# Pair products for the first three sample tiles now pass through a DRAM scratch tensor into the MLP list layout, with matching weights, new semaphores and a reordered engine schedule

A Trainium2 kernel in raw Bass, reviewed for correctness before it was run.

## The reference

~~~python
import numpy as np
import jax
import jax.numpy as jnp
def _softmax(x, axis=-1):
    return jax.nn.softmax(x, axis=axis)
def _gelu(x):
    return jax.nn.gelu(x, approximate=True)
def _silu(x):
    return jax.nn.silu(x)
def _sigmoid(x):
    return jax.nn.sigmoid(x)
def _layernorm(x, axis=-1, eps=1e-05):
    m = jnp.mean(x, axis=axis, keepdims=True)
    v = jnp.var(x, axis=axis, keepdims=True)
    return (x - m) / jnp.sqrt(v + eps)
def _scatter_add(tgt, idx, src, axis=0):
    return tgt.at[idx].add(src)
def _segment_sum(src, seg, n):
    return jax.ops.segment_sum(src, seg, n)
kernel_name = 'mk_dlrm_tower_d1_rec_r8_cd48e0'
def setup_inputs(seed: int=0):
    np.random.seed(seed)
    _w = jnp.asarray
    def _rec_inputs():
        import jax
        import jax.numpy as jnp
        _tk = jax.random.key(seed)
        ids = jnp.stack([jax.random.randint(jax.random.fold_in(_tk, 200 + f), (512,), 0, v, jnp.int32) for f, v in enumerate([12500, 125000, 1250, 1000, 1250, 12500, 1000, 1000, 12500, 1250, 1250, 12500, 1250, 1000, 1000, 1000, 1250, 1000, 12500, 12500, 1250, 12500, 1250, 12500, 1000, 1250])], axis=1)
        tbl_0 = 0.05 * jax.random.normal(jax.random.fold_in(_tk, 500 + 0), (12500, 128), jnp.float32)
        tbl_1 = 0.05 * jax.random.normal(jax.random.fold_in(_tk, 500 + 1), (125000, 128), jnp.float32)
        tbl_2 = 0.05 * jax.random.normal(jax.random.fold_in(_tk, 500 + 2), (1250, 128), jnp.float32)
        tbl_3 = 0.05 * jax.random.normal(jax.random.fold_in(_tk, 500 + 3), (1000, 128), jnp.float32)
        tbl_4 = 0.05 * jax.random.normal(jax.random.fold_in(_tk, 500 + 4), (1250, 128), jnp.float32)
        tbl_5 = 0.05 * jax.random.normal(jax.random.fold_in(_tk, 500 + 5), (12500, 128), jnp.float32)
        tbl_6 = 0.05 * jax.random.normal(jax.random.fold_in(_tk, 500 + 6), (1000, 128), jnp.float32)
        tbl_7 = 0.05 * jax.random.normal(jax.random.fold_in(_tk, 500 + 7), (1000, 128), jnp.float32)
        tbl_8 = 0.05 * jax.random.normal(jax.random.fold_in(_tk, 500 + 8), (12500, 128), jnp.float32)
        tbl_9 = 0.05 * jax.random.normal(jax.random.fold_in(_tk, 500 + 9), (1250, 128), jnp.float32)
        tbl_10 = 0.05 * jax.random.normal(jax.random.fold_in(_tk, 500 + 10), (1250, 128), jnp.float32)
        tbl_11 = 0.05 * jax.random.normal(jax.random.fold_in(_tk, 500 + 11), (12500, 128), jnp.float32)
        tbl_12 = 0.05 * jax.random.normal(jax.random.fold_in(_tk, 500 + 12), (1250, 128), jnp.float32)
        tbl_13 = 0.05 * jax.random.normal(jax.random.fold_in(_tk, 500 + 13), (1000, 128), jnp.float32)
        tbl_14 = 0.05 * jax.random.normal(jax.random.fold_in(_tk, 500 + 14), (1000, 128), jnp.float32)
        tbl_15 = 0.05 * jax.random.normal(jax.random.fold_in(_tk, 500 + 15), (1000, 128), jnp.float32)
        tbl_16 = 0.05 * jax.random.normal(jax.random.fold_in(_tk, 500 + 16), (1250, 128), jnp.float32)
        tbl_17 = 0.05 * jax.random.normal(jax.random.fold_in(_tk, 500 + 17), (1000, 128), jnp.float32)
        tbl_18 = 0.05 * jax.random.normal(jax.random.fold_in(_tk, 500 + 18), (12500, 128), jnp.float32)
        tbl_19 = 0.05 * jax.random.normal(jax.random.fold_in(_tk, 500 + 19), (12500, 128), jnp.float32)
        tbl_20 = 0.05 * jax.random.normal(jax.random.fold_in(_tk, 500 + 20), (1250, 128), jnp.float32)
        tbl_21 = 0.05 * jax.random.normal(jax.random.fold_in(_tk, 500 + 21), (12500, 128), jnp.float32)
        tbl_22 = 0.05 * jax.random.normal(jax.random.fold_in(_tk, 500 + 22), (1250, 128), jnp.float32)
        tbl_23 = 0.05 * jax.random.normal(jax.random.fold_in(_tk, 500 + 23), (12500, 128), jnp.float32)
        tbl_24 = 0.05 * jax.random.normal(jax.random.fold_in(_tk, 500 + 24), (1000, 128), jnp.float32)
        tbl_25 = 0.05 * jax.random.normal(jax.random.fold_in(_tk, 500 + 25), (1250, 128), jnp.float32)
        _rk = jax.random.fold_in(_tk, 7)
        r_dense_features = -0.000520686 + 1.00062 * jax.random.normal(jax.random.fold_in(_rk, 101), (512, 128), jnp.float32)
        W_top1 = 0.0405887 * jax.random.normal(jax.random.fold_in(_tk, 801), (607, 512), jnp.float32)
        W_top2 = 0.0441942 * jax.random.normal(jax.random.fold_in(_tk, 802), (512, 256), jnp.float32)
        W_top3 = 0.0625 * jax.random.normal(jax.random.fold_in(_tk, 803), (256, 1), jnp.float32)
        b_top1 = jnp.zeros((512,), jnp.float32)
        b_top2 = jnp.zeros((256,), jnp.float32)
        return (r_dense_features, ids, tbl_0, tbl_1, tbl_2, tbl_3, tbl_4, tbl_5, tbl_6, tbl_7, tbl_8, tbl_9, tbl_10, tbl_11, tbl_12, tbl_13, tbl_14, tbl_15, tbl_16, tbl_17, tbl_18, tbl_19, tbl_20, tbl_21, tbl_22, tbl_23, tbl_24, tbl_25, W_top1, b_top1, W_top2, b_top2, W_top3)
    r_dense_features, ids, tbl_0, tbl_1, tbl_2, tbl_3, tbl_4, tbl_5, tbl_6, tbl_7, tbl_8, tbl_9, tbl_10, tbl_11, tbl_12, tbl_13, tbl_14, tbl_15, tbl_16, tbl_17, tbl_18, tbl_19, tbl_20, tbl_21, tbl_22, tbl_23, tbl_24, tbl_25, W_top1, b_top1, W_top2, b_top2, W_top3 = _rec_inputs()
    def _L0_rec_setup():
        import jax, jax.numpy as jnp
        import numpy as np
        B, F, D = (2048, 26, 128)
        key = jax.random.key(seed)
        k1, k2 = jax.random.split(key)
        dense_features = jax.random.normal(k1, (B, D), dtype=jnp.float32)
        sparse_values = jax.random.normal(k2, (B, F, D), dtype=jnp.float32)
        return {'dense_features': dense_features, 'sparse_values': sparse_values}
    _L0_rec_all = _L0_rec_setup()
    _L0_rec_in = {k: v for k, v in _L0_rec_all.items() if k in ()}
    del _L0_rec_all
    return {'r_dense_features': r_dense_features, 'ids': ids, 'tbl_0': tbl_0, 'tbl_1': tbl_1, 'tbl_2': tbl_2, 'tbl_3': tbl_3, 'tbl_4': tbl_4, 'tbl_5': tbl_5, 'tbl_6': tbl_6, 'tbl_7': tbl_7, 'tbl_8': tbl_8, 'tbl_9': tbl_9, 'tbl_10': tbl_10, 'tbl_11': tbl_11, 'tbl_12': tbl_12, 'tbl_13': tbl_13, 'tbl_14': tbl_14, 'tbl_15': tbl_15, 'tbl_16': tbl_16, 'tbl_17': tbl_17, 'tbl_18': tbl_18, 'tbl_19': tbl_19, 'tbl_20': tbl_20, 'tbl_21': tbl_21, 'tbl_22': tbl_22, 'tbl_23': tbl_23, 'tbl_24': tbl_24, 'tbl_25': tbl_25, 'W_top1': W_top1, 'b_top1': b_top1, 'W_top2': W_top2, 'b_top2': b_top2, 'W_top3': W_top3}
def reference(r_dense_features, ids, tbl_0, tbl_1, tbl_2, tbl_3, tbl_4, tbl_5, tbl_6, tbl_7, tbl_8, tbl_9, tbl_10, tbl_11, tbl_12, tbl_13, tbl_14, tbl_15, tbl_16, tbl_17, tbl_18, tbl_19, tbl_20, tbl_21, tbl_22, tbl_23, tbl_24, tbl_25, W_top1, b_top1, W_top2, b_top2, W_top3):
    import jax
    import jax.numpy as jnp
    def _L0_rec_ref(dense_features, sparse_values):
        import jax, jax.numpy as jnp
        import numpy as np
        B, F, D = (2048, 26, 128)
        sd = jnp.einsum('bfd,bd->bf', sparse_values, dense_features)
        ss = jnp.einsum('bfd,bgd->bfg', sparse_values, sparse_values)
        iu, ju = jnp.triu_indices(F, k=1)
        pairs = ss[:, iu, ju]
        return jnp.concatenate([dense_features, sd, pairs], axis=1)
    e = jnp.stack([tbl_0[ids[:, 0]], tbl_1[ids[:, 1]], tbl_2[ids[:, 2]], tbl_3[ids[:, 3]], tbl_4[ids[:, 4]], tbl_5[ids[:, 5]], tbl_6[ids[:, 6]], tbl_7[ids[:, 7]], tbl_8[ids[:, 8]], tbl_9[ids[:, 9]], tbl_10[ids[:, 10]], tbl_11[ids[:, 11]], tbl_12[ids[:, 12]], tbl_13[ids[:, 13]], tbl_14[ids[:, 14]], tbl_15[ids[:, 15]], tbl_16[ids[:, 16]], tbl_17[ids[:, 17]], tbl_18[ids[:, 18]], tbl_19[ids[:, 19]], tbl_20[ids[:, 20]], tbl_21[ids[:, 21]], tbl_22[ids[:, 22]], tbl_23[ids[:, 23]], tbl_24[ids[:, 24]], tbl_25[ids[:, 25]]], axis=1)
    z = _L0_rec_ref(r_dense_features, e)
    z = z.reshape(z.shape[0], -1)
    h = jnp.concatenate([z, r_dense_features], axis=1)
    h = jnp.maximum(h @ W_top1 + b_top1, 0.0)
    h = jnp.maximum(h @ W_top2 + b_top2, 0.0)
    y = h @ W_top3
    return y
_drawn_inputs = setup_inputs
def setup_inputs(seed=0):
    import zlib
    import numpy as np
    out = dict(_drawn_inputs(seed))
    spreads = {'b_top1': (0.0, 0.1), 'b_top2': (0.0, 0.1)}
    factors = {}
    for name, (base, spread) in spreads.items():
        noise = np.random.default_rng([zlib.crc32(name.encode()), seed]).standard_normal(out[name].shape)
        drawn = base * np.exp(spread * noise) if base else spread * noise
        out[name] = jnp.asarray(drawn.astype(out[name].dtype))
    for name, factor in factors.items():
        out[name] = (out[name] * factor).astype(out[name].dtype)
    return out
~~~

## The kernel before

This version passed the check below.

~~~python
from contextlib import ExitStack
import concourse.bass as bass
import numpy as np
from concourse import mybir
ALU = mybir.AluOpType
ACT = mybir.ActivationFunctionType
F32 = mybir.dt.float32
BF16 = mybir.dt.bfloat16
F16 = mybir.dt.float16
I32 = mybir.dt.int32
U32 = mybir.dt.uint32
P = 128
D = 128
BATCH = 512
TILES = BATCH // P
N_TABLES = 26
HOT_TABLES = [3, 6, 7, 13, 14, 15]
GATHERED = [t for t in range(N_TABLES) if t not in HOT_TABLES]
N_HOT = len(HOT_TABLES)
N_GATHERED = len(GATHERED)
SLOTS = N_TABLES + 1
FIRST_GATHERED = 1 + N_HOT
SLOT_FEATURE = [0] + [1 + t for t in HOT_TABLES] + [1 + t for t in GATHERED]
HOT_ROWS = 1000
HOT_CHUNKS = 8
HOT_PARTS = HOT_ROWS // HOT_CHUNKS
SIDE = SLOTS - 1
QUADS = 4
QUAD = 32
GROUPS = P // QUADS
UNITS = 2
UNIT_GROUPS = GROUPS // UNITS
PAIR_CHUNKS = -(-SIDE // QUADS)
TRI_ROWS = SIDE * (SIDE + 1) // 2
TRI_CHUNKS = -(-TRI_ROWS // P)
LAST = TILES - 1
TRI_DMAS = SIDE + TRI_CHUNKS - 1
LAST_ROWS = (SIDE - QUADS * (PAIR_CHUNKS - 1)) * QUAD
QUAD_CHUNKS = [len(range(k, SIDE, QUADS)) for k in range(QUADS)]
H1, H2 = 512, 256
H1_TILES, H2_TILES = H1 // P, H2 // P
SET = 4
SETS = N_GATHERED // SET
assert N_GATHERED % SET == 0
ORDER = (
    [("hot", 0), ("turn", 0, 0), ("hot", 1), ("turn", 0, 1), ("hot", 2), ("turn", 0, 2), ("hot", 3),
     ("turn", 0, 3), ("hot", 4), ("turn", 0, 4), ("hot", 5), ("turn", 1, 0), ("turn", 1, 1), ("turn", 1, 2),
     ("gram", 0, 0), ("turn", 1, 3), ("gram", 0, 1), ("turn", 1, 4), ("gram", 1, 0), ("mlp1", 0),
     ("gram", 1, 1), ("mlp2", 0), ("turn", 2, 0), ("mlp3", 0), ("mlp1", 1), ("turn", 2, 1), ("turn", 2, 2),
     ("mlp2", 1), ("turn", 2, 3), ("mlp3", 1), ("turn", 2, 4), ("gram", 2, 0), ("gram", 2, 1),
     ("turn", 3, 0), ("turn", 3, 1), ("mlp1", 2), ("turn", 3, 2), ("mlp2", 2), ("turn", 3, 3), ("mlp3", 2),
     ("turn", 3, 4), ("gram", 3, 0), ("gram", 3, 1), ("mlp1", 3), ("mlp2", 3), ("mlp3", 3)]
)
def pair_row(a, b):
    a, b = min(a, b), max(a, b)
    return D + a * (SLOTS - 1) - a * (a - 1) // 2 + (b - a - 1)
def tri_runs():
    for right in range(SIDE):
        left = 0
        while left <= right:
            chunk, at = divmod(right * (right + 1) // 2 + left, P)
            n = min(right + 1 - left, P - at)
            yield right, left, n, chunk, at
            left += n
def build(nc, dense_t, ids, hot_ids, tables, hot_tables, w1_pairs, w1_tri, w1_dense, w2, w3, b1, b2, ident, hot_row, y):
    with ExitStack() as ctx:
        def sb(name, shape, dt):
            return ctx.enter_context(nc.sbuf_tensor(name, shape, dt))
        def psum(name, shape, dt=F32):
            return ctx.enter_context(nc.psum_tensor(name, shape, dt))
        def sem(name):
            return ctx.enter_context(nc.semaphore(name))
        vec = sb("vec", [P, BATCH, SLOTS], F32)
        rows = sb("rows", [P, 2, N_GATHERED, D], F32)
        ids_sb = sb("ids_sb", [P, TILES, N_GATHERED], I32)
        hot_ids_sb = sb("hot_ids_sb", [HOT_PARTS, 2, BATCH], I32)
        hot_ids_f = sb("hot_ids_f", [HOT_PARTS, 2, BATCH], F16)
        one_hot = sb("one_hot", [HOT_PARTS, 2, HOT_CHUNKS, BATCH], BF16)
        table = sb("table", [HOT_PARTS, 3, HOT_CHUNKS * D], F32)
        rest1 = sb("rest1", [HOT_PARTS, 2, HOT_CHUNKS * D], F32)
        rest2 = sb("rest2", [HOT_PARTS, 2, HOT_CHUNKS * D], F32)
        gram_sb = sb("gram_sb", [SIDE, 2, SIDE, P], F32)
        tri = sb("tri", [P, 2, TRI_CHUNKS, P], F32)
        pair = sb("pair", [P, PAIR_CHUNKS, P], F32)
        dense_sb = sb("dense_sb", [P, BATCH], F32)
        w1p = sb("w1p", [P, PAIR_CHUNKS, H1], F32)
        w1t = sb("w1t", [P, TRI_CHUNKS, H1], F32)
        w1d = sb("w1d", [P, 2, H1], F32)
        w1s = w1d[:, 0, :]
        w2_sb = sb("w2_sb", [P, H1_TILES, H2], F32)
        small = sb("small", [P, H2_TILES + H1_TILES + H2_TILES], F32)
        w3_sb = small[:, 0:H2_TILES]
        b1_sb = small[:, H2_TILES:H2_TILES + H1_TILES]
        b2_sb = small[:, H2_TILES + H1_TILES:]
        ident_sb = sb("ident_sb", [P, P], F32)
        hot_row_sb = sb("hot_row_sb", [P, HOT_CHUNKS], F32)
        h1_sb = sb("h1_sb", [P, 2, H1_TILES, P], F32)
        h2_sb = sb("h2_sb", [P, 2, H2_TILES, P], F32)
        y_sb = sb("y_sb", [1, BATCH], F32)
        turn_ps = psum("turn_ps", [P, 2, SET, P])
        hot_ps = psum("hot_ps", [P, BATCH])
        gram_ps = psum("gram_ps", [P, 2, 512])
        h1_ps = psum("h1_ps", [P, 2, 512])
        h2_ps = psum("h2_ps", [P, 512])
        ids_in = sem("ids_in")
        hot_ids_in = [sem(f"hot_ids_in{i}") for i in range(N_HOT)]
        table_in = [sem(f"table_in{i}") for i in range(N_HOT)]
        hot_row_in = sem("hot_row_in")
        ident_in = sem("ident_in")
        dense_in = sem("dense_in")
        w1d_in = sem("w1d_in")
        w1p_in = sem("w1p_in")
        w1t_in = sem("w1t_in")
        tri_in = [sem(f"tri_in{i}") for i in range(2)]
        mlp_in = sem("mlp_in")
        rows_in = [[sem(f"rows_in{t}_{q}") for q in range(SETS)] for t in range(TILES)]
        zeroed = sem("zeroed")
        dense_set = sem("dense_set")
        w1_summed = sem("w1_summed")
        ids_cast = sem("ids_cast")
        hot_ready = sem("hot_ready")
        rest1_ready = sem("rest1_ready")
        rest2_ready = sem("rest2_ready")
        hot_done = sem("hot_done")
        hot_out = sem("hot_out")
        turn_done = sem("turn_done")
        turn_out = sem("turn_out")
        gram_done = sem("gram_done")
        act_pairs = sem("act_pairs")
        dve_pairs = sem("dve_pairs")
        mlp1_done = sem("mlp1_done")
        act_h1 = sem("act_h1")
        dve_h1 = sem("dve_h1")
        mlp2_done = sem("mlp2_done")
        act_h2 = sem("act_h2")
        dve_h2 = sem("dve_h2")
        mlp3_done = sem("mlp3_done")
        y_set = sem("y_set")
        y_stored = sem("y_stored")
        def sample_slots(t):
            return vec[:, t * P:(t + 1) * P, :].rearrange("d (j g) s -> d j g s", j=QUADS)
        def h1_tile(m):
            return h1_ps[:, m // 2, (m % 2) * P:(m % 2 + 1) * P]
        def h2_tile(m):
            return (h2_ps, hot_ps)[m][:, 0:P]
        def gram_slot(t, u):
            return (t * UNITS + u) % 2
        def pair_copy(copy, t, u, j, k):
            n = QUAD_CHUNKS[k]
            src = gram_ps[QUAD * j:QUAD * j + SIDE, gram_slot(t, u), 0:UNIT_GROUPS * SIDE]
            src = src.rearrange("f (g r) -> f r g", r=SIDE)[:, k:SIDE:QUADS, :]
            at = j * GROUPS + u * UNIT_GROUPS
            return copy(pair[QUAD * k:QUAD * k + SIDE, 0:n, at:at + UNIT_GROUPS], src)
        def gram_copy(copy, t, u, j):
            src = gram_ps[QUAD * j:QUAD * j + SIDE, gram_slot(t, u), 0:UNIT_GROUPS * SIDE]
            at = j * GROUPS + u * UNIT_GROUPS
            return copy(gram_sb[:, t % 2, :, at:at + UNIT_GROUPS], src.rearrange("f (g r) -> f r g", r=SIDE))
        def tri_total(t):
            return 16 * TRI_DMAS * (t // 2 + 1)
        block = ctx.enter_context(nc.Block())
        @block.sync
        def _(sp):
            sp.dma_start(ids_sb[:, :, :], ids).then_inc(ids_in, 16)
            for i in range(N_HOT):
                if i >= 2:
                    sp.wait_ge(ids_cast, i - 1)
                sp.dma_start(hot_ids_sb[:, i % 2, :], hot_ids[i].partition_broadcast(HOT_PARTS)
                             ).then_inc(hot_ids_in[i], 16)
                if i >= 3:
                    sp.wait_ge(hot_done, i - 2)
                    sp.wait_ge(rest1_ready, i - 2)
                sp.dma_start(table[:, i % 3, :], hot_tables[i].rearrange("(p c) d -> p (c d)", c=HOT_CHUNKS)
                             ).then_inc(table_in[i], 16)
                if i == 2:
                    sp.dma_start(dense_sb[:, :], dense_t).then_inc(dense_in, 16)
                    sp.dma_start(w1d[:, :, :], w1_dense).then_inc(w1d_in, 16)
                    sp.dma_start(w1t[:, :, :], w1_tri).then_inc(w1t_in, 16)
                    sp.dma_start(w2_sb[:, :, :], w2.rearrange("(c p) m -> p c m", p=P)).then_inc(mlp_in, 16)
                    sp.dma_start(small[:, 0:H2_TILES], w3).then_inc(mlp_in, 16)
                    sp.dma_start(small[:, H2_TILES:H2_TILES + H1_TILES], b1).then_inc(mlp_in, 16)
                    sp.dma_start(small[:, H2_TILES + H1_TILES:], b2).then_inc(mlp_in, 16)
            sp.dma_start(w1p[:, :, :], w1_pairs).then_inc(w1p_in, 16)
            for t in range(LAST):
                sp.wait_ge(act_pairs, UNITS * (t + 1))
                sp.wait_ge(dve_pairs, UNITS * (t + 1))
                if t >= 2:
                    sp.wait_ge(mlp1_done, t - 1)
                for right, left, n, chunk, at in tri_runs():
                    sp.dma_start(tri[at:at + n, t % 2, chunk, :], gram_sb[left:left + n, t % 2, right, :]
                                 ).then_inc(tri_in[t % 2], 16)
            sp.wait_ge(y_set, TILES)
            sp.dma_start(y, y_sb[:, :]).then_inc(y_stored, 16)
            sp.wait_ge(y_stored, 16)
        @block.gpsimd
        def _(pool):
            pool.wait_ge(ids_in, 16)
            for t in range(TILES):
                for n in range(N_GATHERED):
                    if t >= 2 and n % SET == 0:
                        pool.wait_ge(turn_done, (t - 2) * SETS + n // SET + 1)
                    pool.indirect_dma_start(
                        rows[:, t % 2, n, :], None, tables[n],
                        bass.IndirectOffsetOnAxis(ids_sb[:, t, n:n + 1].bitcast(U32), 0),
                    ).then_inc(rows_in[t][n // SET], 16)
        @block.tensor
        def _(pe):
            def hot(i):
                pe.wait_ge(table_in[i], 16)
                if i:
                    pe.wait_ge(hot_out, i)
                parts = [table[:, i % 3], rest1[:, i % 2], rest2[:, i % 2]]
                ready = [None, rest1_ready, rest2_ready]
                for n in range(3):
                    if ready[n] is not None:
                        pe.wait_ge(ready[n], i + 1)
                    high = parts[n].bitcast(BF16).rearrange("p (c d h) -> p c d h", d=D, h=2)[:, :, :, 1]
                    for c in range(HOT_CHUNKS):
                        if n == 0:
                            pe.wait_ge(hot_ready, i * HOT_CHUNKS + c + 1)
                        mm = pe.matmul(hot_ps[:, :], high[:, c, :], one_hot[:, i % 2, c, :],
                                       start=(n == 0 and c == 0), stop=(n == 2 and c == HOT_CHUNKS - 1))
                mm.then_inc(hot_done, 1)
            def turn(t, q):
                at = t * SETS + q
                if at == 0:
                    pe.wait_ge(ident_in, 16)
                pe.wait_ge(rows_in[t][q], 16 * SET)
                if at >= 2:
                    pe.wait_ge(turn_out, at - 1)
                for n in range(SET):
                    mm = pe.transpose(turn_ps[:, at % 2, n, :], rows[:, t % 2, q * SET + n, :], ident_sb[:, :])
                mm.then_inc(turn_done, 1)
            def gram(t, u):
                at = t * UNITS + u
                pe.wait_ge(turn_out, (t + 1) * SETS)
                pe.wait_ge(hot_out, N_HOT)
                pe.wait_ge(dense_set, 1)
                if at >= 2:
                    pe.wait_ge(act_pairs, at - 1)
                    pe.wait_ge(dve_pairs, at - 1)
                of = sample_slots(t)
                for g in range(UNIT_GROUPS):
                    for j in range(QUADS):
                        own = of[:, j, u * UNIT_GROUPS + g, :]
                        mm = pe.matmul(gram_ps[QUAD * j:QUAD * j + SIDE, at % 2, g * SIDE:(g + 1) * SIDE],
                                       own[:, 0:SIDE], own[:, 1:SLOTS], start=True, stop=True)
                mm.then_inc(gram_done, 1)
            def mlp1(t):
                if t == 0:
                    pe.wait_ge(w1_summed, 1)
                    pe.wait_ge(w1t_in, 16)
                else:
                    pe.wait_ge(act_h1, t)
                    pe.wait_ge(dve_h1, t)
                if t < LAST:
                    pe.wait_ge(tri_in[t % 2], tri_total(t))
                    chunks, weight, value, last_rows = TRI_CHUNKS, w1t, tri[:, t % 2], TRI_ROWS - P * (TRI_CHUNKS - 1)
                else:
                    pe.wait_ge(w1p_in, 16)
                    pe.wait_ge(act_pairs, UNITS * (t + 1))
                    pe.wait_ge(dve_pairs, UNITS * (t + 1))
                    chunks, weight, value, last_rows = PAIR_CHUNKS, w1p, pair, LAST_ROWS
                for m in range(H1_TILES):
                    cols = slice(m * P, (m + 1) * P)
                    pe.matmul(h1_tile(m), w1s[:, cols], dense_sb[:, t * P:(t + 1) * P], start=True, stop=False)
                    for c in range(chunks):
                        k = P if c < chunks - 1 else last_rows
                        mm = pe.matmul(h1_tile(m), weight[0:k, c, cols], value[0:k, c, :],
                                       start=False, stop=(c == chunks - 1))
                mm.then_inc(mlp1_done, 1)
            def mlp2(t):
                if t == 0:
                    pe.wait_ge(mlp_in, 64)
                else:
                    pe.wait_ge(act_h2, t)
                    pe.wait_ge(dve_h2, t)
                    pe.wait_ge(y_set, t)
                pe.wait_ge(act_h1, t + 1)
                pe.wait_ge(dve_h1, t + 1)
                for m in range(H2_TILES):
                    for c in range(H1_TILES):
                        mm = pe.matmul(h2_tile(m), w2_sb[:, c, m * P:(m + 1) * P],
                                       h1_sb[:, t % 2, c, :], start=(c == 0), stop=(c == H1_TILES - 1))
                mm.then_inc(mlp2_done, 1)
            def mlp3(t):
                pe.wait_ge(act_h2, t + 1)
                pe.wait_ge(dve_h2, t + 1)
                if t:
                    pe.wait_ge(y_set, t)
                for c in range(H2_TILES):
                    mm = pe.matmul(h2_ps[0:1, P:2 * P], w3_sb[:, c:c + 1], h2_sb[:, t % 2, c, :],
                                   start=(c == 0), stop=(c == H2_TILES - 1))
                mm.then_inc(mlp3_done, 1)
            steps = {"hot": hot, "turn": turn, "gram": gram, "mlp1": mlp1, "mlp2": mlp2, "mlp3": mlp3}
            for name, *args in ORDER:
                steps[name](*args)
        @block.scalar
        def _(act):
            act.dma_start(hot_row_sb[:, :], hot_row).then_inc(hot_row_in, 16)
            act.dma_start(ident_sb[:, :], ident).then_inc(ident_in, 16)
            def hot(i):
                act.wait_ge(hot_done, i + 1)
                act.copy(vec[:, :, 1 + i], hot_ps[:, :]).then_inc(hot_out, 1)
            def turn(t, q):
                at = t * SETS + q
                slot = FIRST_GATHERED + q * SET
                act.wait_ge(turn_done, at + 1)
                act.copy(vec[:, t * P:(t + 1) * P, slot:slot + SET],
                         turn_ps[:, at % 2, :, :].rearrange("d n b -> d b n")).then_inc(turn_out, 1)
            def gram(t, u):
                at = t * UNITS + u
                act.wait_ge(gram_done, at + 1)
                if t < LAST and t >= 2:
                    act.wait_ge(tri_in[t % 2], tri_total(t - 2))
                if t == LAST:
                    act.wait_ge(zeroed, 1)
                for j in (0, 1):
                    if t < LAST:
                        last = gram_copy(act.copy, t, u, j)
                    else:
                        for k in range(QUADS):
                            last = pair_copy(act.copy, t, u, j, k)
                last.then_inc(act_pairs, 1)
            def mlp1(t):
                act.wait_ge(mlp1_done, t + 1)
                if t == 0:
                    act.wait_ge(mlp_in, 64)
                if t >= 2:
                    act.wait_ge(mlp2_done, t - 1)
                for m in (0, 1):
                    last = act.activation(h1_sb[:, t % 2, m, :], h1_tile(m), ACT.Relu, bias=b1_sb[:, m:m + 1])
                last.then_inc(act_h1, 1)
            def mlp2(t):
                act.wait_ge(mlp2_done, t + 1)
                if t >= 2:
                    act.wait_ge(mlp3_done, t - 1)
                act.activation(h2_sb[:, t % 2, 0, :], h2_tile(0), ACT.Relu, bias=b2_sb[:, 0:1]).then_inc(act_h2, 1)
            def mlp3(t):
                act.wait_ge(mlp3_done, t + 1)
                act.copy(y_sb[:, t * P:(t + 1) * P], h2_ps[0:1, P:2 * P]).then_inc(y_set, 1)
            steps = {"hot": hot, "turn": turn, "gram": gram, "mlp1": mlp1, "mlp2": mlp2, "mlp3": mlp3}
            for name, *args in ORDER:
                steps[name](*args)
        @block.vector
        def _(dve):
            def prepare_hot(i):
                if i == 0:
                    dve.wait_ge(hot_row_in, 16)
                dve.wait_ge(hot_ids_in[i], 16)
                if i >= 2:
                    dve.wait_ge(hot_done, i - 1)
                dve.tensor_copy(hot_ids_f[:, i % 2, :], hot_ids_sb[:, i % 2, :]).then_inc(ids_cast, 1)
                dve.wait_ge(ids_cast, i + 1)
                for c in range(HOT_CHUNKS):
                    dve.tensor_scalar(one_hot[:, i % 2, c, :], hot_ids_f[:, i % 2, :],
                                      hot_row_sb[0:HOT_PARTS, c:c + 1], None, ALU.is_equal).then_inc(hot_ready, 1)
                dve.wait_ge(table_in[i], 16)
                dve.tensor_tensor(rest1[:, i % 2, :], table[:, i % 3, :], high_half(table[:, i % 3, :]),
                                  ALU.subtract).then_inc(rest1_ready, 1)
                dve.wait_ge(rest1_ready, i + 1)
                dve.tensor_tensor(rest2[:, i % 2, :], rest1[:, i % 2, :], high_half(rest1[:, i % 2, :]),
                                  ALU.subtract).then_inc(rest2_ready, 1)
            def high_half(x):
                return x.bitcast(BF16).rearrange("p (n h) -> p n h", h=2)[:, :, 1]
            def hot(i):
                if i + 2 < N_HOT:
                    prepare_hot(i + 2)
                if i == 1:
                    dve.wait_ge(dense_in, 16)
                    dve.tensor_copy(vec[:, :, 0], dense_sb[:, :]).then_inc(dense_set, 1)
                    dve.wait_ge(w1d_in, 16)
                    dve.tensor_tensor(w1s[:, :], w1d[:, 0, :], w1d[:, 1, :], ALU.add).then_inc(w1_summed, 1)
            def turn(t, q):
                pass
            def gram(t, u):
                at = t * UNITS + u
                dve.wait_ge(gram_done, at + 1)
                if t < LAST and t >= 2:
                    dve.wait_ge(tri_in[t % 2], tri_total(t - 2))
                if t == LAST:
                    dve.wait_ge(zeroed, 1)
                for j in (2, 3):
                    if t < LAST:
                        last = gram_copy(dve.tensor_copy, t, u, j)
                    else:
                        for k in range(QUADS):
                            last = pair_copy(dve.tensor_copy, t, u, j, k)
                last.then_inc(dve_pairs, 1)
            def mlp1(t):
                dve.wait_ge(mlp1_done, t + 1)
                if t == 0:
                    dve.wait_ge(mlp_in, 64)
                if t >= 2:
                    dve.wait_ge(mlp2_done, t - 1)
                for m in (2, 3):
                    last = dve.tensor_scalar(h1_sb[:, t % 2, m, :], h1_tile(m), b1_sb[:, m:m + 1], 0.0,
                                             ALU.add, ALU.max)
                last.then_inc(dve_h1, 1)
            def mlp2(t):
                dve.wait_ge(mlp2_done, t + 1)
                if t >= 2:
                    dve.wait_ge(mlp3_done, t - 1)
                dve.tensor_scalar(h2_sb[:, t % 2, 1, :], h2_tile(1), b2_sb[:, 1:2], 0.0,
                                  ALU.add, ALU.max).then_inc(dve_h2, 1)
            def mlp3(t):
                pass
            prepare_hot(0)
            prepare_hot(1)
            dve.memset(pair[:, :, :], 0.0).then_inc(zeroed, 1)
            steps = {"hot": hot, "turn": turn, "gram": gram, "mlp1": mlp1, "mlp2": mlp2, "mlp3": mlp3}
            for name, *args in ORDER:
                steps[name](*args)
def kernel(**inputs):
    import concourse.bacc as bacc
    from concourse.bass_utils import run_bass_kernel_spmd
    a = {k: np.asarray(v) for k, v in inputs.items()}
    w1 = a["W_top1"]
    w1_pairs = np.zeros((P, PAIR_CHUNKS, H1), np.float32)
    for right in range(1, SLOTS):
        c, k = divmod(right - 1, QUADS)
        for left in range(right):
            w1_pairs[k * QUAD + left, c] = w1[pair_row(SLOT_FEATURE[left], SLOT_FEATURE[right])]
    w1_tri = np.zeros((P, TRI_CHUNKS, H1), np.float32)
    for right, left, n, chunk, at in tri_runs():
        for i in range(n):
            w1_tri[at + i, chunk] = w1[pair_row(SLOT_FEATURE[left + i], SLOT_FEATURE[right + 1])]
    ids = a["ids"].reshape(TILES, P, N_TABLES)
    arrays = {
        "dense_t": a["r_dense_features"].T,
        "ids": ids[:, :, GATHERED].transpose(1, 0, 2),
        "hot_ids": a["ids"][:, HOT_TABLES].T,
        "w1_pairs": w1_pairs,
        "w1_tri": w1_tri,
        "w1_dense": np.stack([w1[0:D], w1[-D:]], axis=1),
        "w2": a["W_top2"],
        "w3": a["W_top3"].reshape(H2_TILES, P).T,
        "b1": a["b_top1"].reshape(H1_TILES, P).T,
        "b2": a["b_top2"].reshape(H2_TILES, P).T,
        "ident": np.eye(P, dtype=np.float32),
        "hot_row": np.arange(P * HOT_CHUNKS, dtype=np.float32).reshape(P, HOT_CHUNKS),
    }
    arrays |= {f"tbl_{t}": a[f"tbl_{t}"] for t in range(N_TABLES)}
    arrays = {k: np.ascontiguousarray(v) for k, v in arrays.items()}
    nc = bacc.Bacc("TRN2", target_bir_lowering=False, num_devices=1)
    aps = {k: nc.dram_tensor(k, v.shape, mybir.dt.from_np(v.dtype), kind="ExternalInput").ap()
           for k, v in arrays.items()}
    y = nc.dram_tensor("y", (BATCH, 1), F32, kind="ExternalOutput").ap()
    build(nc, aps["dense_t"], aps["ids"], aps["hot_ids"], [aps[f"tbl_{t}"] for t in GATHERED],
          [aps[f"tbl_{t}"] for t in HOT_TABLES], aps["w1_pairs"], aps["w1_tri"], aps["w1_dense"], aps["w2"], aps["w3"],
          aps["b1"], aps["b2"], aps["ident"], aps["hot_row"], y.rearrange("b o -> o b"))
    r = run_bass_kernel_spmd(nc, [arrays], core_ids=[0])
    return r.results[0]["y"]
~~~

## The change

For tiles 0 to 2 the 26 by 26 gram of each sample must become a list of rows spread over 128 partitions, so that the first MLP layer can contract over it. The earlier version moved the triangle with 28 small SBUF-to-SBUF DMAs per tile. This version writes the gram to DRAM in two block stores, a 13 by 26 block and a 13 by 13 block, and reads it back in two loads as a 507-row list. Entries that repeat a pair or stand for none get zero weights, and the step order is shifted to give the round trip time to finish.

~~~diff
--- before.py
+++ after.py
@@ -30,12 +30,14 @@
 GROUPS = P // QUADS
 UNITS = 2
 UNIT_GROUPS = GROUPS // UNITS
 PAIR_CHUNKS = -(-SIDE // QUADS)
-TRI_ROWS = SIDE * (SIDE + 1) // 2
-TRI_CHUNKS = -(-TRI_ROWS // P)
+HALF = SIDE // 2
+WIDE_ROWS = HALF * SIDE
+LIST_ROWS = WIDE_ROWS + HALF * HALF
+LIST_CHUNKS = -(-LIST_ROWS // P)
+LIST_LAST = LIST_ROWS - P * (LIST_CHUNKS - 1)
 LAST = TILES - 1
-TRI_DMAS = SIDE + TRI_CHUNKS - 1
 LAST_ROWS = (SIDE - QUADS * (PAIR_CHUNKS - 1)) * QUAD
 QUAD_CHUNKS = [len(range(k, SIDE, QUADS)) for k in range(QUADS)]
 H1, H2 = 512, 256
 H1_TILES, H2_TILES = H1 // P, H2 // P
@@ -43,27 +45,24 @@
 SETS = N_GATHERED // SET
 assert N_GATHERED % SET == 0
 ORDER = (
     [("hot", 0), ("turn", 0, 0), ("hot", 1), ("turn", 0, 1), ("hot", 2), ("turn", 0, 2), ("hot", 3),
-     ("turn", 0, 3), ("hot", 4), ("turn", 0, 4), ("hot", 5), ("turn", 1, 0), ("turn", 1, 1), ("turn", 1, 2),
-     ("gram", 0, 0), ("turn", 1, 3), ("gram", 0, 1), ("turn", 1, 4), ("gram", 1, 0), ("mlp1", 0),
-     ("gram", 1, 1), ("mlp2", 0), ("turn", 2, 0), ("mlp3", 0), ("mlp1", 1), ("turn", 2, 1), ("turn", 2, 2),
-     ("mlp2", 1), ("turn", 2, 3), ("mlp3", 1), ("turn", 2, 4), ("gram", 2, 0), ("gram", 2, 1),
-     ("turn", 3, 0), ("turn", 3, 1), ("mlp1", 2), ("turn", 3, 2), ("mlp2", 2), ("turn", 3, 3), ("mlp3", 2),
-     ("turn", 3, 4), ("gram", 3, 0), ("gram", 3, 1), ("mlp1", 3), ("mlp2", 3), ("mlp3", 3)]
+     ("turn", 0, 3), ("hot", 4), ("turn", 0, 4), ("hot", 5), ("turn", 1, 0), ("turn", 1, 1),
+     ("gram", 0, 0), ("turn", 1, 2), ("gram", 0, 1), ("turn", 1, 3), ("turn", 1, 4), ("gram", 1, 0),
+     ("gram", 1, 1), ("mlp1", 0), ("turn", 2, 0), ("mlp2", 0), ("turn", 2, 1), ("mlp3", 0),
+     ("mlp1", 1), ("turn", 2, 2), ("turn", 2, 3), ("mlp2", 1), ("turn", 2, 4), ("mlp3", 1), ("gram", 2, 0),
+     ("gram", 2, 1), ("turn", 3, 0), ("turn", 3, 1), ("turn", 3, 2), ("turn", 3, 3), ("mlp1", 2),
+     ("mlp2", 2), ("turn", 3, 4), ("mlp3", 2), ("gram", 3, 0), ("gram", 3, 1), ("mlp1", 3), ("mlp2", 3),
+     ("mlp3", 3)]
 )
 def pair_row(a, b):
     a, b = min(a, b), max(a, b)
     return D + a * (SLOTS - 1) - a * (a - 1) // 2 + (b - a - 1)
-def tri_runs():
-    for right in range(SIDE):
-        left = 0
-        while left <= right:
-            chunk, at = divmod(right * (right + 1) // 2 + left, P)
-            n = min(right + 1 - left, P - at)
-            yield right, left, n, chunk, at
-            left += n
-def build(nc, dense_t, ids, hot_ids, tables, hot_tables, w1_pairs, w1_tri, w1_dense, w2, w3, b1, b2, ident, hot_row, y):
+def list_row(left, right):
+    if left < HALF:
+        return left * SIDE + right
+    return WIDE_ROWS + (left - HALF) * HALF + right - HALF
+def build(nc, dense_t, ids, hot_ids, tables, hot_tables, w1_pairs, w1_list, w1_dense, w2, w3, b1, b2, ident, hot_row, gram_dram, y):
     with ExitStack() as ctx:
         def sb(name, shape, dt):
             return ctx.enter_context(nc.sbuf_tensor(name, shape, dt))
         def psum(name, shape, dt=F32):
@@ -79,13 +78,13 @@
         table = sb("table", [HOT_PARTS, 3, HOT_CHUNKS * D], F32)
         rest1 = sb("rest1", [HOT_PARTS, 2, HOT_CHUNKS * D], F32)
         rest2 = sb("rest2", [HOT_PARTS, 2, HOT_CHUNKS * D], F32)
         gram_sb = sb("gram_sb", [SIDE, 2, SIDE, P], F32)
-        tri = sb("tri", [P, 2, TRI_CHUNKS, P], F32)
+        listed = sb("listed", [P, 2, LIST_CHUNKS, P], F32)
         pair = sb("pair", [P, PAIR_CHUNKS, P], F32)
         dense_sb = sb("dense_sb", [P, BATCH], F32)
         w1p = sb("w1p", [P, PAIR_CHUNKS, H1], F32)
-        w1t = sb("w1t", [P, TRI_CHUNKS, H1], F32)
+        w1l = sb("w1l", [P, LIST_CHUNKS, H1], F32)
         w1d = sb("w1d", [P, 2, H1], F32)
         w1s = w1d[:, 0, :]
         w2_sb = sb("w2_sb", [P, H1_TILES, H2], F32)
         small = sb("small", [P, H2_TILES + H1_TILES + H2_TILES], F32)
@@ -109,10 +108,11 @@
         ident_in = sem("ident_in")
         dense_in = sem("dense_in")
         w1d_in = sem("w1d_in")
         w1p_in = sem("w1p_in")
-        w1t_in = sem("w1t_in")
-        tri_in = [sem(f"tri_in{i}") for i in range(2)]
+        w1l_in = sem("w1l_in")
+        grams_stored = [sem(f"grams_stored{t}") for t in range(LAST)]
+        listed_in = [sem(f"listed_in{t}") for t in range(LAST)]
         mlp_in = sem("mlp_in")
         rows_in = [[sem(f"rows_in{t}_{q}") for q in range(SETS)] for t in range(TILES)]
         zeroed = sem("zeroed")
         dense_set = sem("dense_set")
@@ -154,10 +154,8 @@
         def gram_copy(copy, t, u, j):
             src = gram_ps[QUAD * j:QUAD * j + SIDE, gram_slot(t, u), 0:UNIT_GROUPS * SIDE]
             at = j * GROUPS + u * UNIT_GROUPS
             return copy(gram_sb[:, t % 2, :, at:at + UNIT_GROUPS], src.rearrange("f (g r) -> f r g", r=SIDE))
-        def tri_total(t):
-            return 16 * TRI_DMAS * (t // 2 + 1)
         block = ctx.enter_context(nc.Block())
         @block.sync
         def _(sp):
             sp.dma_start(ids_sb[:, :, :], ids).then_inc(ids_in, 16)
@@ -173,22 +171,29 @@
                              ).then_inc(table_in[i], 16)
                 if i == 2:
                     sp.dma_start(dense_sb[:, :], dense_t).then_inc(dense_in, 16)
                     sp.dma_start(w1d[:, :, :], w1_dense).then_inc(w1d_in, 16)
-                    sp.dma_start(w1t[:, :, :], w1_tri).then_inc(w1t_in, 16)
+                    sp.dma_start(w1l[:, :, :], w1_list).then_inc(w1l_in, 16)
                     sp.dma_start(w2_sb[:, :, :], w2.rearrange("(c p) m -> p c m", p=P)).then_inc(mlp_in, 16)
                     sp.dma_start(small[:, 0:H2_TILES], w3).then_inc(mlp_in, 16)
                     sp.dma_start(small[:, H2_TILES:H2_TILES + H1_TILES], b1).then_inc(mlp_in, 16)
                     sp.dma_start(small[:, H2_TILES + H1_TILES:], b2).then_inc(mlp_in, 16)
             sp.dma_start(w1p[:, :, :], w1_pairs).then_inc(w1p_in, 16)
             for t in range(LAST):
                 sp.wait_ge(act_pairs, UNITS * (t + 1))
                 sp.wait_ge(dve_pairs, UNITS * (t + 1))
+                sp.dma_start(gram_dram[t, 0:WIDE_ROWS, :].rearrange("(l r) b -> l r b", r=SIDE),
+                             gram_sb[0:HALF, t % 2, :, :]).then_inc(grams_stored[t], 16)
+                sp.dma_start(gram_dram[t, WIDE_ROWS:LIST_ROWS, :].rearrange("(l r) b -> l r b", r=HALF),
+                             gram_sb[HALF:SIDE, t % 2, HALF:SIDE, :]).then_inc(grams_stored[t], 16)
                 if t >= 2:
                     sp.wait_ge(mlp1_done, t - 1)
-                for right, left, n, chunk, at in tri_runs():
-                    sp.dma_start(tri[at:at + n, t % 2, chunk, :], gram_sb[left:left + n, t % 2, right, :]
-                                 ).then_inc(tri_in[t % 2], 16)
+                sp.wait_ge(grams_stored[t], 32)
+                sp.dma_start(listed[:, t % 2, 0:LIST_CHUNKS - 1, :],
+                             gram_dram[t, 0:P * (LIST_CHUNKS - 1), :].rearrange("(c p) b -> p c b", p=P)
+                             ).then_inc(listed_in[t], 16)
+                sp.dma_start(listed[0:LIST_LAST, t % 2, LIST_CHUNKS - 1, :],
+                             gram_dram[t, P * (LIST_CHUNKS - 1):LIST_ROWS, :]).then_inc(listed_in[t], 16)
             sp.wait_ge(y_set, TILES)
             sp.dma_start(y, y_sb[:, :]).then_inc(y_stored, 16)
             sp.wait_ge(y_stored, 16)
         @block.gpsimd
@@ -247,15 +252,15 @@
                 mm.then_inc(gram_done, 1)
             def mlp1(t):
                 if t == 0:
                     pe.wait_ge(w1_summed, 1)
-                    pe.wait_ge(w1t_in, 16)
+                    pe.wait_ge(w1l_in, 16)
                 else:
                     pe.wait_ge(act_h1, t)
                     pe.wait_ge(dve_h1, t)
                 if t < LAST:
-                    pe.wait_ge(tri_in[t % 2], tri_total(t))
-                    chunks, weight, value, last_rows = TRI_CHUNKS, w1t, tri[:, t % 2], TRI_ROWS - P * (TRI_CHUNKS - 1)
+                    pe.wait_ge(listed_in[t], 32)
+                    chunks, weight, value, last_rows = LIST_CHUNKS, w1l, listed[:, t % 2], LIST_LAST
                 else:
                     pe.wait_ge(w1p_in, 16)
                     pe.wait_ge(act_pairs, UNITS * (t + 1))
                     pe.wait_ge(dve_pairs, UNITS * (t + 1))
@@ -310,9 +315,9 @@
             def gram(t, u):
                 at = t * UNITS + u
                 act.wait_ge(gram_done, at + 1)
                 if t < LAST and t >= 2:
-                    act.wait_ge(tri_in[t % 2], tri_total(t - 2))
+                    act.wait_ge(grams_stored[t - 2], 32)
                 if t == LAST:
                     act.wait_ge(zeroed, 1)
                 for j in (0, 1):
                     if t < LAST:
@@ -375,9 +380,9 @@
             def gram(t, u):
                 at = t * UNITS + u
                 dve.wait_ge(gram_done, at + 1)
                 if t < LAST and t >= 2:
-                    dve.wait_ge(tri_in[t % 2], tri_total(t - 2))
+                    dve.wait_ge(grams_stored[t - 2], 32)
                 if t == LAST:
                     dve.wait_ge(zeroed, 1)
                 for j in (2, 3):
                     if t < LAST:
@@ -419,19 +424,20 @@
     for right in range(1, SLOTS):
         c, k = divmod(right - 1, QUADS)
         for left in range(right):
             w1_pairs[k * QUAD + left, c] = w1[pair_row(SLOT_FEATURE[left], SLOT_FEATURE[right])]
-    w1_tri = np.zeros((P, TRI_CHUNKS, H1), np.float32)
-    for right, left, n, chunk, at in tri_runs():
-        for i in range(n):
-            w1_tri[at + i, chunk] = w1[pair_row(SLOT_FEATURE[left + i], SLOT_FEATURE[right + 1])]
+    w1_list = np.zeros((P, LIST_CHUNKS, H1), np.float32)
+    for left in range(SIDE):
+        for right in range(left, SIDE):
+            chunk, at = divmod(list_row(left, right), P)
+            w1_list[at, chunk] = w1[pair_row(SLOT_FEATURE[left], SLOT_FEATURE[right + 1])]
     ids = a["ids"].reshape(TILES, P, N_TABLES)
     arrays = {
         "dense_t": a["r_dense_features"].T,
         "ids": ids[:, :, GATHERED].transpose(1, 0, 2),
         "hot_ids": a["ids"][:, HOT_TABLES].T,
         "w1_pairs": w1_pairs,
-        "w1_tri": w1_tri,
+        "w1_list": w1_list,
         "w1_dense": np.stack([w1[0:D], w1[-D:]], axis=1),
         "w2": a["W_top2"],
         "w3": a["W_top3"].reshape(H2_TILES, P).T,
         "b1": a["b_top1"].reshape(H1_TILES, P).T,
@@ -443,10 +449,11 @@
     arrays = {k: np.ascontiguousarray(v) for k, v in arrays.items()}
     nc = bacc.Bacc("TRN2", target_bir_lowering=False, num_devices=1)
     aps = {k: nc.dram_tensor(k, v.shape, mybir.dt.from_np(v.dtype), kind="ExternalInput").ap()
            for k, v in arrays.items()}
+    gram_dram = nc.dram_tensor("gram_dram", (LAST, LIST_ROWS, P), F32).ap()
     y = nc.dram_tensor("y", (BATCH, 1), F32, kind="ExternalOutput").ap()
     build(nc, aps["dense_t"], aps["ids"], aps["hot_ids"], [aps[f"tbl_{t}"] for t in GATHERED],
-          [aps[f"tbl_{t}"] for t in HOT_TABLES], aps["w1_pairs"], aps["w1_tri"], aps["w1_dense"], aps["w2"], aps["w3"],
-          aps["b1"], aps["b2"], aps["ident"], aps["hot_row"], y.rearrange("b o -> o b"))
+          [aps[f"tbl_{t}"] for t in HOT_TABLES], aps["w1_pairs"], aps["w1_list"], aps["w1_dense"], aps["w2"], aps["w3"],
+          aps["b1"], aps["b2"], aps["ident"], aps["hot_row"], gram_dram, y.rearrange("b o -> o b"))
     r = run_bass_kernel_spmd(nc, [arrays], core_ids=[0])
     return r.results[0]["y"]
~~~

## The check

The check is the build for the chip, then a run in the instruction-level simulator with its race detector on. The run must end, and the outputs must be finite and agree with the reference within bounds. The ways it can end:

A. it passes
B. a data race: two accesses to the same memory (SBUF, PSUM or DRAM) that nothing orders, a PSUM bank conflict among them
C. a semaphore race: a wait that different increments can meet, or an increment or clear that is not ordered with a wait and can change what the wait sees
D. deadlock or hang: instructions wait on each other for ever, whether the build finds the cycle, the simulator stops, or the run times out
E. NaN or inf turns up in an output or on the way
F. wrong values: finite, but they differ from the reference by more than the check allows
G. a read of memory that was never written or still holds another tile's data, or an access out of bounds
H. the build refuses the kernel: no space, an operand or instruction that the hardware rules do not allow, or a check of the builder such as low-precision accumulation
I. the chip stops the program with an error

## The review, before the run

**DRAM scratch, write then read.** This is the only new memory path, so it carries the most risk.
- SP waits for `act_pairs` and `dve_pairs` at `UNITS * (t + 1)`, then issues two stores, each adding 16 to `grams_stored[t]`.
- It executes `sp.wait_ge(grams_stored[t], 32)` before either load. 32 is the full total of both DMAs, so partial engine completions cannot meet the wait early.
- Each `t` has its own slice of `gram_dram`, written once, so no slice is reused.

**Coverage of the list.**
- `HALF` is 13, `WIDE_ROWS` 338, `LIST_ROWS` 507, `LIST_CHUNKS` 4 and `LIST_LAST` 123.
- The stores fill rows 0..337 and 338..506. The loads read 0..383 and 384..506, so every row read was written.
- The matmul reads 128, 128, 128 and 123 partitions (`k = P if c < chunks - 1 else last_rows`), so the unloaded tail of chunk 3 is never touched.
- The stores also read part of the half of `gram_sb` that the old triangle skipped. `gram_copy` fills all 26 partitions, all 26 right indices and, over four `j` and two `u`, all 128 samples.

**Layout against weights.**
- `gram_sb[left, slot, right, b]` holds the product of slots `left` and `right + 1`.
- The first store puts it at row `left*26 + right`. The second puts it at `338 + (left-13)*13 + (right-13)`. `list_row` gives the same rows.
- The load uses `"(c p) b -> p c b"`, which agrees with `divmod(list_row(left, right), P)`.
- The host loop visits `right >= left` only, which is 351 pairs, once each. For `left >= 13` this implies `right >= 13`, so the small block suffices.
- The other entries of `w1_list` are zero, and the values they multiply are finite dot products.

**Reuse of `gram_sb`.** Only `t = 2` rewrites a slot, slot 0. ACT and DVE both wait `grams_stored[t - 2]` at 32 first. Tile 3 uses `pair`.

**Reuse of `listed`.** The loads at `t = 2` overwrite what `mlp1(0)` read. SP waits `mlp1_done` at `t - 1 = 1`. PE waits `listed_in[t]` at 32, the full total of two loads, on a semaphore private to that tile.

**New order.**
- All 20 turns, 8 grams, 6 hot steps and 12 MLP steps appear once, in ascending order within each kind. PE, ACT and DVE walk the same list.
- No hazard rests on interleaving alone. Turns wait `turn_out`, grams wait `turn_out` and both pair counts, `mlp1` waits `act_h1` and `dve_h1`, and `mlp2` and `mlp3` wait `y_set` and the h2 counts.
- `mlp2(0)` reuses `hot_ps` after gram steps that waited `hot_out` at `N_HOT`.

**Deadlock.**
- `mlp1(0)` needs the store of tile 0, which needs `act_pairs` and `dve_pairs` at 2. `gram(0,1)` precedes it on both engines.
- `mlp1(2)` needs pair counts of 6 and `mlp1_done` at 1. Both are met by earlier steps.
- The gpsimd gathers for tile 3 wait only on tile 1 turns.

**PSUM.** The banks total 2 + 1 + 2 + 2 + 1 = 8, unchanged. In `gram_ps`, ACT reads quadrants 0 and 1 and DVE reads 2 and 3. `h1_ps` is split by bank between them.

**Space.** Per partition, `listed` grows to 4096 bytes and `w1l` to 8192. The sum of all SBUF tensors is 203,136 bytes. The Trainium skill (SBUF — State Buffer) gives about 208 KiB usable, or 212,992 bytes. About 70 semaphores are declared, against the 256 on the core, of which some are reserved.

**DMA shapes.** The stores are [13, 26, 128] and [13, 13, 128]; the loads are [128, 3, 128] and [123, 128]. Both sides of each agree, and partition is dim 0 on the SBUF side. Thirteen or 123 partitions use fewer engines, but the completion count is still 16.

**Names.** No use of `tri`, `w1t`, `tri_total` or `TRI_*` remains.

**Numerics.** The arithmetic stays fp32 with a changed summation order and added zero terms.

**Least trusted place.** `nc.dram_tensor("gram_dram", (LAST, LIST_ROWS, P), F32)` passes no `kind` and relies on a default for an internal tensor. Behind it comes the store-to-load ordering through DRAM, which the wait at 32 closes.

Chances: A 92%, B 2%, C 1%, D 1%, E 0.5%, F 1%, G 0.5%, H 1.5%, I 0.5%.

Forecast: A

## The result

The version passed the check.

## Why

The check passed. No run with a part left out is shown, so the ordering argument below comes from the code.

**Store, then load, through `gram_dram`.** Two stores each add 16 to `grams_stored[t]`, and SP executes `sp.wait_ge(grams_stored[t], 32)` before issuing either load. The Trainium skill (DMA: Bandwidth & Descriptors) says that issue order on one queue does not make written data visible to a later read. It says only the full completion count does. The total here is exactly 32, and each tile has its own semaphore and its own slice. A wait at 16 would be wrong: the first load takes rows 0 to 383, while the first store ends at row 337, so rows 338 to 383 come from the second store.

**The last chunk.** The list has 507 rows, so chunk 3 holds 123. The load fills `listed[0:LIST_LAST, ...]`, and the matmul uses `k = P if c < chunks - 1 else last_rows`, with `last_rows` set to `LIST_LAST`. With 128 rows there, it would read five partitions that nothing wrote. The simulator fills them with NaN, and a zero weight does not remove NaN.

**One layout, stated three times.** The stores place a wide pair at `left*26 + right` and a narrow one at `338 + (left-13)*13 + (right-13)`. The loads put row `c*128 + p` at partition `p`, chunk `c`. On the host, `divmod(list_row(left, right), P)` uses the same numbers. The loop `for right in range(left, SIDE)` gives each of the 351 pairs one weight. The remaining 156 rows have zero weight and hold finite products. Starting `right` at 0 would weight repeated pairs and self products, giving finite wrong values.

**Reuse of `gram_sb`.** Tile 2 writes the slot of tile 0. ACT and DVE both execute `wait_ge(grams_stored[t - 2], 32)` first. The old wait covered DMAs that read `gram_sb` straight into the list. The new stores are now the only readers of `gram_sb`, so waiting for them is enough. In this order the wait is also implied: `mlp1(0)` precedes `gram(2, 0)` on PE, ACT and DVE, and it follows the loads that SP issues after both stores of tile 0 have finished. The explicit wait keeps the reuse safe if the steps are moved.

**Reuse of `listed`.** The tile 2 loads overwrite what `mlp1(0)` reads. `sp.wait_ge(mlp1_done, t - 1)` stands before the loads and asks for 1. The stores moved ahead of it, which is safe because they do not touch `listed`. PE then waits for 32 on `listed_in[t]`, the total of two loads.

**The new order.** PE, ACT and DVE walk the same list, and each kind of step still ascends. `gram(0, 1)` comes before `mlp1(0)`, and `gram(2, 1)` before `mlp1(2)`, so the pair counts SP needs are produced before PE stops for the list. Putting `mlp1(2)` ahead of `gram(2, 1)` would leave PE waiting for loads that need a count only the later gram step leads to.

**The build.** `gram_dram` is declared without a `kind`; the build accepted it. The SBUF tensors sum to 203,136 bytes per partition, and PSUM uses all eight banks as before.

**Not settled.** Whether the round trip is faster than the 28 small copies, and how large the numerical error is, are not shown.

## On a chip

A run on a chip is not shown, so the time of the DRAM round trip and the real behaviour of the two DMAs counting on one semaphore remain open (not run). The ordering rests on the full-count waits in the code and on the rule in the Trainium skill (DMA: Bandwidth & Descriptors). ACT and DVE also still read one PSUM bank at once in different quadrants, which the Trainium skill (PSUM — Partial Sum Buffer) reports as clean when measured on trn2.

## The review in hindsight

The forecast of A was right. The deciding step was the first one: counting two stores of 16 against `sp.wait_ge(grams_stored[t], 32)`, together with the check that the stores cover rows 0..337 and 338..506 and the loads 0..383 and 384..506. The second decisive step compared the store addresses, the load pattern and `list_row` by formula, which closed wrong values.

Two places were thinner than the rest. "No hazard rests on interleaving alone" was supported by naming the waits for each kind of step; the counts were not worked through at every changed position. The place it trusted least, the `gram_dram` declaration without `kind`, was left to a presumed default; no line of the kernel closes it. The passing build does.

## What to carry to other kernels

When data is moved through DRAM and read back, count the increments of every store the load depends on, and check whether one load spans the output of several stores. Wait for the full total, on a semaphore that no other transfer in flight shares. When a list is padded with zero weights, check that every row the matmul reads has been written, since zero times an unwritten value is not safely zero. When a copy becomes two hops, work out again which DMA is the last reader of each reused buffer.
